# A change to a kernel

A Trainium2 kernel in raw Bass. Each change is traced through the code before it is run; then its result is given, and at the end why.

## The inputs

From the reference program:

~~~python
kernel_name = 'mk_dlrm_tower_d1_rec_r8_5de726'
~~~

The reference program's inputs, by name, type and shape:

~~~text
dense_ctx: float32 [1024, 16]
ids: int32 [1024, 32]
tbl_0: float32 [125000, 64]
tbl_1: float32 [125000, 64]
tbl_2: float32 [12500, 64]
tbl_3: float32 [1250, 64]
tbl_4: float32 [1000, 64]
tbl_5: float32 [1000, 64]
tbl_6: float32 [12500, 64]
tbl_7: float32 [1000, 64]
tbl_8: float32 [1250, 64]
tbl_9: float32 [1250, 64]
tbl_10: float32 [125000, 64]
tbl_11: float32 [12500, 64]
tbl_12: float32 [1250, 64]
tbl_13: float32 [1000, 64]
tbl_14: float32 [12500, 64]
tbl_15: float32 [1250, 64]
tbl_16: float32 [1250, 64]
tbl_17: float32 [1250, 64]
tbl_18: float32 [1000, 64]
tbl_19: float32 [1250, 64]
tbl_20: float32 [1250, 64]
tbl_21: float32 [1250, 64]
tbl_22: float32 [1250, 64]
tbl_23: float32 [1000, 64]
tbl_24: float32 [1000, 64]
tbl_25: float32 [1000, 64]
tbl_26: float32 [1250, 64]
tbl_27: float32 [12500, 64]
tbl_28: float32 [12500, 64]
tbl_29: float32 [1250, 64]
tbl_30: float32 [12500, 64]
tbl_31: float32 [1250, 64]
W_top1: float32 [512, 512]
b_top1: float32 [512]
W_top2: float32 [512, 256]
b_top2: float32 [256]
W_top3: float32 [256, 1]
L0_rec_kernel: float32 [64, 496, 64]
~~~

## The kernel

This version passes the check below.

~~~python
from contextlib import ExitStack
import numpy as np
import concourse.bass as bass
from concourse import mybir
F32 = mybir.dt.float32
I32 = mybir.dt.int32
ALU = mybir.AluOpType
ACT = mybir.ActivationFunctionType
P = 128
BATCH, FIELDS, EMBED, DENSE = 1024, 32, 64, 16
HIDDEN1, HIDDEN2 = 512, 256
CHUNK = 256
CHUNKS = BATCH // CHUNK
SUBS = CHUNK // P
TILES = BATCH // P
COUPLES = FIELDS // 2
QUADS = FIELDS // 4
NQUAD = CHUNKS * QUADS
MT1, MT2 = HIDDEN1 // P, HIDDEN2 // P
W = 2 * CHUNK
def unit_list():
    units = []
    for k in range(QUADS):
        units.append((k, None, None))
        for m in (2 * k, 2 * k + 1):
            units += [(k, m, 2 * cp) for cp in range(k)]
    return units
UNITS = unit_list()
NU = len(UNITS)
NUNIT = CHUNKS * NU
FIRST_OF = [k * k for k in range(QUADS)]
BIL_RING, PROD_RING, IN_RING, GATHER_RING = 3, 10, 2, 6
BATCH_UNITS = 4
BATCHES = NUNIT // BATCH_UNITS
GROUP_BATCHES = 8
BANKS = 2
GROUPS = 2 * BANKS
REDUCE_LAG = 2
SEL_WIDTH = 30 + 32
K_DMA = 8
def block_list():
    blocks = [[], []]
    for k, m, c in UNITS:
        for i in range(2):
            for s in range(2):
                f = 4 * k
                if m is not None:
                    blocks[s].append((2 * m + s, 2 * (c + i), 2 * (c + i) + 1, None, None))
                elif i == 0:
                    blocks[s].append((f + 2 + s, f, f + 1, None, None))
                else:
                    blocks[s].append([(f + 2, f, f + 3, None, None), (f + 1, f, f + 2, None, None)][s])
    return blocks[0] + blocks[1]
BLOCKS = block_list()
NBLK = len(BLOCKS)
def slot_row(slot):
    s = slot % 64
    return slot // 64, 32 * (s % 4) + 2 * (s // 4)
def z_row(b, side):
    s, n = divmod(b, 2 * NU)
    u, i = divmod(n, 2)
    if UNITS[u][1] is not None:
        bank, row = slot_row(2 * u + s)
        return 2 * bank + i, row + side
    if i == 1 and side != s:
        bank, row = slot_row(2 * u + 1)
        return 2 * bank, row + side
    bank, row = slot_row(2 * u)
    return 2 * bank + (s if i == 0 else 0), row + (side if i == 0 else s)
FREE_ROWS = sorted({(g, r) for g in range(GROUPS) for r in range(P)}
                   - {z_row(b, side) for b in range(NBLK) for side in range(2)})
def dense_of(k, side):
    bank, row = slot_row(2 * FIRST_OF[k] + 1)
    return FREE_ROWS.index((2 * bank + 1, row + side))
def pair_index(i, j):
    return i * (2 * FIELDS - i - 1) // 2 + j - i - 1
def transpose_unit(n):
    q, k = divmod(n, QUADS)
    first = q * NU + FIRST_OF[k]
    return max(first - 3, q * NU + FIRST_OF[k - 1] + 1) if k else max(first - 3, 0)
TRANSPOSED_AT = [[n for n in range(NQUAD) if transpose_unit(n) == u] for u in range(NUNIT)]
PIECES = ["l1a", "l1b", "l2", "l3"]
PIECE_UNITS = [6, 10, 14, 18]
HEAD_AT = {(q + 1) * NU + u: (q, i) for q in range(CHUNKS - 1) for i, u in enumerate(PIECE_UNITS)}
def interaction_tower(nc, ids, tables, dense_rows, k_blocks, w1, b1, w2, b2, w3, ident, selector, y):
    ctx = ExitStack()
    with ctx:
        def sb(name, shape, dt=F32):
            return ctx.enter_context(nc.sbuf_tensor(name, shape, dt))
        def pb(name, shape):
            return ctx.enter_context(nc.psum_tensor(name, shape, F32))
        def sem(name):
            return ctx.enter_context(nc.semaphore(name))
        ids_sb = sb("ids_sb", [P, TILES, FIELDS], I32)
        ident_sb = sb("ident_sb", [P, P])
        sel_sb = sb("sel_sb", [P, SEL_WIDTH])
        b1_sb = sb("b1_sb", [P, MT1])
        b2_sb = sb("b2_sb", [P, MT2])
        w1_sb = sb("w1_sb", [P, GROUPS, HIDDEN1])
        w2_sb = sb("w2_sb", [P, MT1, HIDDEN2])
        w3_sb = sb("w3_sb", [P, MT2])
        k_sb = sb("k_sb", [P, 2 * NU, P])
        gathered = sb("gathered", [P, GATHER_RING, SUBS, 2 * P])
        emb = sb("emb", [P, 2, COUPLES, CHUNK])
        prod = sb("prod", [P, PROD_RING, 2, W])
        inner = sb("inner", [P, IN_RING, W])
        z_sb = sb("z_sb", [P, BANKS, W])
        h1_sb = sb("h1_sb", [P, MT1, CHUNK])
        h2_sb = sb("h2_sb", [P, MT2, CHUNK])
        y_sb = sb("y_sb", [P, TILES])
        bil = [pb(f"bil{i}", [P, 2, W]) for i in range(BIL_RING)]
        z_ps = pb("z_ps", [P, W])
        side_ps = pb("side_ps", [P, W])
        ids_loaded = sem("ids_loaded")
        consts_loaded = sem("consts_loaded")
        head_loaded = sem("head_loaded")
        k_loaded = [sem(f"k_loaded{k}") for k in range(QUADS)]
        quad_gathered = [sem(f"quad_gathered{i}") for i in range(GATHER_RING)]
        quad_transposed = sem("quad_transposed")
        emb_kept = sem("emb_kept")
        unit_done = sem("unit_done")
        unit_multiplied = sem("unit_multiplied")
        batch_reduced = sem("batch_reduced")
        inner_cleared = sem("inner_cleared")
        dense_placed = [sem(f"dense_placed{i}") for i in range(IN_RING)]
        z_copied = sem("z_copied")
        head_done = sem("head_done")
        head_kept = sem("head_kept")
        y_stored = sem("y_stored")
        block = ctx.enter_context(nc.Block())
        def batch_of(unit):
            return unit // BATCH_UNITS
        def inner_unit(n):
            q, k = divmod(n, QUADS)
            return q * NU + FIRST_OF[k]
        @block.sync
        def _(sp):
            sp.dma_start(ids_sb[:, :, :], ids.rearrange("(p t) f -> p t f", p=P)).then_inc(ids_loaded, 16)
            def load_k(k):
                for first in range(2 * k * k, 2 * (k + 1) * (k + 1), K_DMA):
                    last = min(first + K_DMA, 2 * (k + 1) * (k + 1))
                    for s in range(2):
                        sp.dma_start(k_sb[s * EMBED:(s + 1) * EMBED, first:last, :].rearrange("p n h -> p (n h)"),
                                     k_blocks[:, (s * 2 * NU + first) * P:(s * 2 * NU + last) * P])\
                          .then_inc(k_loaded[k], 16)
            def place_dense(n):
                q, k = divmod(n, QUADS)
                if n < IN_RING:
                    sp.wait_ge(inner_cleared, 1)
                else:
                    sp.wait_ge(batch_reduced, batch_of(inner_unit(n - IN_RING)) + 1)
                for s in range(2):
                    sp.dma_start(inner[s * EMBED:s * EMBED + 1, n % IN_RING, CHUNK:W],
                                 dense_rows[dense_of(k, s):dense_of(k, s) + 1, q * CHUNK:(q + 1) * CHUNK])\
                      .then_inc(dense_placed[n % IN_RING], 16)
            load_k(0)
            sp.dma_start(ident_sb[:, :], ident).then_inc(consts_loaded, 16)
            sp.dma_start(sel_sb[:, :], selector).then_inc(consts_loaded, 16)
            for n in range(IN_RING):
                place_dense(n)
            for k in range(1, 4):
                load_k(k)
            for k in range(4, QUADS):
                sp.wait_ge(emb_kept, k - 3)
                load_k(k)
            sp.dma_start(w1_sb[:, :, :], w1.rearrange("(g p) n -> p g n", p=P)).then_inc(head_loaded, 16)
            sp.dma_start(w2_sb[:, :, :], w2.rearrange("(g p) n -> p g n", p=P)).then_inc(head_loaded, 16)
            sp.dma_start(w3_sb[:, :], w3).then_inc(head_loaded, 16)
            sp.dma_start(b1_sb[:, :], b1).then_inc(head_loaded, 16)
            sp.dma_start(b2_sb[:, :], b2).then_inc(head_loaded, 16)
            for n in range(IN_RING, NQUAD):
                place_dense(n)
            sp.wait_ge(head_kept, CHUNKS * (MT1 + MT2 + 1))
            sp.dma_start(y.rearrange("(p t) o -> p (t o)", p=P), y_sb[:, :]).then_inc(y_stored, 16)
            sp.wait_ge(y_stored, 16)
        @block.gpsimd
        def _(pool):
            pool.wait_ge(ids_loaded, 16)
            for n in range(NQUAD):
                q, k = divmod(n, QUADS)
                if n >= GATHER_RING:
                    pool.wait_ge(quad_transposed, n - GATHER_RING + 1)
                for f in range(4):
                    for t in range(SUBS):
                        field = 4 * k + f
                        pool.indirect_dma_start(
                            gathered[:, n % GATHER_RING, t, f * EMBED:(f + 1) * EMBED], None, tables[field],
                            bass.IndirectOffsetOnAxis(ap=ids_sb[:, q * SUBS + t, field:field + 1], axis=0),
                        ).then_inc(quad_gathered[n % GATHER_RING], 16)
        @block.scalar
        def _(act):
            def keep_quad(n):
                q, k = divmod(n, QUADS)
                act.wait_ge(quad_transposed, n + 1)
                if q >= 2:
                    act.wait_ge(unit_multiplied, (q - 1) * NU)
                act.activation(emb[:, q % 2, 2 * k:2 * k + 2, :].rearrange("p c b -> p (c b)"), side_ps[:, :],
                               ACT.Copy).then_inc(emb_kept, 1)
            def copy_z(q, g):
                act.wait_ge(batch_reduced, (q * BANKS + g + 1) * GROUP_BATCHES)
                if q:
                    act.wait_ge(head_done, (q - 1) * len(PIECES) + 2)
                act.activation(z_sb[:, g, :], z_ps[:, :], ACT.Copy).then_inc(z_copied, 1)
            def keep_head(q, i, banks):
                act.wait_ge(head_done, q * len(PIECES) + i + 1)
                if PIECES[i] in ("l1a", "l1b"):
                    for j in range(2):
                        n = 2 * i + j
                        act.activation(h1_sb[:, n, :], banks[:, j * CHUNK:(j + 1) * CHUNK], ACT.Relu,
                                       bias=b1_sb[:, n:n + 1]).then_inc(head_kept, 1)
                elif PIECES[i] == "l2":
                    for n in range(MT2):
                        act.activation(h2_sb[:, n, :], banks[:, n * CHUNK:(n + 1) * CHUNK], ACT.Relu,
                                       bias=b2_sb[:, n:n + 1]).then_inc(head_kept, 1)
                else:
                    act.activation(y_sb[:, q * SUBS:(q + 1) * SUBS], banks[:, 0:SUBS], ACT.Copy).then_inc(head_kept, 1)
            for u in range(NUNIT):
                for n in TRANSPOSED_AT[u]:
                    keep_quad(n)
                if u == min(HEAD_AT):
                    act.wait_ge(head_loaded, 16 * 5)
                if u in HEAD_AT:
                    keep_head(*HEAD_AT[u], side_ps)
                done = u - REDUCE_LAG
                if done >= 0 and (done + 1) % (BATCH_UNITS * GROUP_BATCHES) == 0:
                    copy_z(done // NU, done % NU // (BATCH_UNITS * GROUP_BATCHES))
            copy_z(CHUNKS - 1, BANKS - 1)
            for i in range(len(PIECES)):
                keep_head(CHUNKS - 1, i, bil[i % BIL_RING][:, 0, :])
        @block.vector
        def _(dve):
            dve.memset(inner[:, :, CHUNK:W], 0.0).then_inc(inner_cleared, 1)
            for u in range(NUNIT):
                q, (k, m, c) = u // NU, UNITS[u % NU]
                x_y, out, e = bil[u % BIL_RING], prod[:, u % PROD_RING, :, :], emb[:, q % 2, :, :]
                dve.wait_ge(unit_done, u + 1)
                if u >= PROD_RING:
                    dve.wait_ge(batch_reduced, batch_of(u - PROD_RING) + 1)
                if m is None:
                    n = q * QUADS + k
                    a, b = 2 * k, 2 * k + 1
                    if n >= IN_RING:
                        dve.wait_ge(batch_reduced, batch_of(inner_unit(n - IN_RING)) + 1)
                    dve.tensor_tensor(out[:, 0, :].rearrange("p (j b) -> p j b", j=2), x_y[:, :, 0:CHUNK],
                                      e[:, a:a + 1, :].to_broadcast([P, 2, CHUNK]), ALU.mult)
                    dve.tensor_tensor(inner[EMBED:P, n % IN_RING, 0:CHUNK], x_y[EMBED:P, 0, CHUNK:W],
                                      e[EMBED:P, b, :], ALU.mult)
                    dve.tensor_tensor(inner[0:EMBED, n % IN_RING, 0:CHUNK], x_y[0:EMBED, 1, CHUNK:W],
                                      e[0:EMBED, a, :], ALU.mult).then_inc(unit_multiplied, 1)
                else:
                    both = e[:, c:c + 2, :].rearrange("p c b -> p (c b)").unsqueeze(1)
                    dve.tensor_tensor(out, x_y[:, :, :], both.to_broadcast([P, 2, W]), ALU.mult)\
                       .then_inc(unit_multiplied, 1)
        @block.tensor
        def _(pe):
            def transpose_quad(u, n):
                pe.wait_ge(quad_gathered[n % GATHER_RING], 16 * 4 * SUBS * (n // GATHER_RING + 1))
                if n:
                    pe.wait_ge(emb_kept, n)
                pieces = kept_before(u)
                if pieces:
                    pe.wait_ge(head_kept, pieces)
                for c in range(2):
                    for t in range(SUBS):
                        last = pe.transpose(side_ps[:, c * CHUNK + t * P:c * CHUNK + (t + 1) * P],
                                            gathered[:, n % GATHER_RING, t, c * P:(c + 1) * P], ident_sb[:, :])
                last.then_inc(quad_transposed, 1)
            def kept_count(q, i):
                return q * (MT1 + MT2 + 1) + [0, 2, 4, 6][i]
            def kept_before(u):
                at = [HEAD_AT[v] for v in HEAD_AT if v < u]
                return max((kept_count(q, i) + (1 if PIECES[i] == "l3" else 2) for q, i in at), default=0)
            def bilinear(u):
                q, (k, m, c) = u // NU, UNITS[u % NU]
                if u % NU == FIRST_OF[k]:
                    if q == 0:
                        pe.wait_ge(k_loaded[k], 32 * -(-(4 * k + 2) // K_DMA))
                    pe.wait_ge(emb_kept, q * QUADS + k + 1)
                if u >= BIL_RING:
                    pe.wait_ge(unit_multiplied, u - BIL_RING + 1)
                out, e = bil[u % BIL_RING], emb[:, q % 2, :, :]
                for i in range(2):
                    n = 2 * (u % NU) + i
                    for s in range(2):
                        rows = slice(s * EMBED, (s + 1) * EMBED)
                        if m is not None:
                            j = m
                        elif i == 0:
                            j = 2 * k + 1
                        else:
                            j = 2 * k + 1 if s == 0 else 2 * k
                        last = pe.matmul(out[:, s, i * CHUNK:(i + 1) * CHUNK], k_sb[rows, n, :], e[rows, j, :],
                                         start=True, stop=True)
                last.then_inc(unit_done, 1)
            def reduce_batch(b):
                pe.wait_ge(unit_multiplied, (b + 1) * BATCH_UNITS)
                if b and b % GROUP_BATCHES == 0:
                    pe.wait_ge(z_copied, b // GROUP_BATCHES)
                for u in range(b * BATCH_UNITS, (b + 1) * BATCH_UNITS):
                    q, (k, m, _) = u // NU, UNITS[u % NU]
                    for i in range(2):
                        slot = 2 * (u % NU) + i
                        _, row = slot_row(slot)
                        col, r = row // 32, row % 32
                        moving = prod[:, u % PROD_RING, i, :]
                        if m is None and i == 1:
                            n = q * QUADS + k
                            pe.wait_ge(dense_placed[n % IN_RING], 32 * (n // IN_RING + 1))
                            moving = inner[:, n % IN_RING, :]
                        last = pe.matmul(z_ps[32 * col:32 * (col + 1), :], sel_sb[:, 30 - r:62 - r], moving,
                                         start=r == 0, stop=r == 30, tile_position=(0, 32 * col))
                last.then_inc(batch_reduced, 1)
            def z_rows(g):
                return z_sb[:, g // 2, (g % 2) * CHUNK:(g % 2 + 1) * CHUNK]
            def head(q, i, bank):
                done = q * (MT1 + MT2 + 1)
                if PIECES[i] in ("l1a", "l1b"):
                    pe.wait_ge(z_copied, (q + 1) * BANKS)
                    for j in range(2):
                        n = 2 * i + j
                        for g in range(GROUPS):
                            last = pe.matmul(bank[:, j * CHUNK:(j + 1) * CHUNK], w1_sb[:, g, n * P:(n + 1) * P],
                                             z_rows(g), start=g == 0, stop=g == GROUPS - 1)
                elif PIECES[i] == "l2":
                    pe.wait_ge(head_kept, done + MT1)
                    for n in range(MT2):
                        for g in range(MT1):
                            last = pe.matmul(bank[:, n * CHUNK:(n + 1) * CHUNK], w2_sb[:, g, n * P:(n + 1) * P],
                                             h1_sb[:, g, :], start=g == 0, stop=g == MT1 - 1)
                else:
                    pe.wait_ge(head_kept, done + MT1 + MT2)
                    for t in range(SUBS):
                        for g in range(MT2):
                            last = pe.matmul(bank[:, t:t + 1], h2_sb[:, g, t * P:(t + 1) * P], w3_sb[:, g:g + 1],
                                             start=g == 0, stop=g == MT2 - 1)
                last.then_inc(head_done, 1)
            def side_head(u):
                q, i = HEAD_AT[u]
                if u == min(HEAD_AT):
                    pe.wait_ge(head_loaded, 16 * 5)
                quads = sum(len(TRANSPOSED_AT[v]) for v in range(u + 1))
                pe.wait_ge(emb_kept, quads)
                if kept_before(u):
                    pe.wait_ge(head_kept, kept_before(u))
                head(q, i, side_ps)
            pe.wait_ge(consts_loaded, 32)
            for u in range(NUNIT):
                for n in TRANSPOSED_AT[u]:
                    transpose_quad(u, n)
                bilinear(u)
                done = u - REDUCE_LAG
                if done >= 0 and (done + 1) % BATCH_UNITS == 0:
                    reduce_batch(batch_of(done))
                if u in HEAD_AT:
                    side_head(u)
            reduce_batch(BATCHES - 1)
            pe.wait_ge(unit_multiplied, NUNIT)
            for i in range(len(PIECES)):
                head(CHUNKS - 1, i, bil[i % BIL_RING][:, 0, :])
def kernel(**inputs):
    import concourse.bacc as bacc
    from concourse.bass_utils import run_bass_kernel_spmd
    get = {k: np.asarray(v) for k, v in inputs.items()}
    k = get["L0_rec_kernel"]
    k_blocks = np.empty((EMBED, NBLK, 2, EMBED), k.dtype)
    order = np.full((GROUPS, P), -1, np.int64)
    for b, (j, above, below, _, _) in enumerate(BLOCKS):
        for s, i in enumerate((above, below)):
            pair = pair_index(min(i, j), max(i, j))
            k_blocks[:, b, s] = k[:, pair] if i < j else k[:, pair].T
            order[z_row(b, s)] = pair
    order[order < 0] = FIELDS * (FIELDS - 1) // 2 + np.arange(DENSE)
    selector = np.zeros((P, SEL_WIDTH), np.float32)
    for s in range(2):
        selector[s * EMBED:(s + 1) * EMBED, SEL_WIDTH - 32 + s] = 1.0
    dense = get["dense_ctx"].reshape(P, TILES, DENSE).transpose(2, 1, 0).reshape(DENSE, BATCH)
    arrays = {
        "ids": get["ids"],
        "dense_rows": dense,
        "k_blocks": k_blocks.reshape(EMBED, -1),
        "w1": get["W_top1"][order.ravel()],
        "b1": get["b_top1"].reshape(MT1, P).T,
        "w2": get["W_top2"],
        "b2": get["b_top2"].reshape(MT2, P).T,
        "w3": get["W_top3"].reshape(MT2, P).T,
        "ident": np.eye(P, dtype=np.float32),
        "selector": selector,
    }
    arrays |= {f"tbl_{f}": get[f"tbl_{f}"] for f in range(FIELDS)}
    arrays = {f"in_{name}": np.ascontiguousarray(a) for name, a in arrays.items()}
    nc = bacc.Bacc("TRN2", target_bir_lowering=False, num_devices=1)
    aps = {name[3:]: nc.dram_tensor(name, a.shape, mybir.dt.from_np(a.dtype), kind="ExternalInput").ap()
           for name, a in arrays.items()}
    y = nc.dram_tensor("out_y", (BATCH, 1), F32, kind="ExternalOutput").ap()
    tables = [aps.pop(f"tbl_{f}") for f in range(FIELDS)]
    interaction_tower(nc, tables=tables, y=y, **aps)
    r = run_bass_kernel_spmd(nc, [arrays], core_ids=[0])
    return r.results[0]["out_y"]
~~~

## The check

Each version is built for the chip and then run in the instruction-level simulator with its race detector on. The run must end, and the outputs must be finite and agree with the reference within bounds. A version can fail by a data race, a semaphore race, a deadlock, NaN or inf, wrong values, a read of memory that it has not written, or a refusal by the build. The simulator fills memory that was never written with NaN and refuses most reads of bytes that still belong to an earlier tile.

## Change 1, to the kernel above

~~~diff
--- before.py
+++ after.py
@@ -9,15 +9,16 @@
 P = 128
 BATCH, FIELDS, EMBED, DENSE = 1024, 32, 64, 16
 HIDDEN1, HIDDEN2 = 512, 256
-CHUNK = 256
-CHUNKS = BATCH // CHUNK
-SUBS = CHUNK // P
+WIDTHS = [256, 256, 256, 256]
+CHUNKS = len(WIDTHS)
+FROM = [sum(WIDTHS[:q]) for q in range(CHUNKS)]
+CHUNK = max(WIDTHS)
 TILES = BATCH // P
 COUPLES = FIELDS // 2
 QUADS = FIELDS // 4
 NQUAD = CHUNKS * QUADS
 MT1, MT2 = HIDDEN1 // P, HIDDEN2 // P
-W = 2 * CHUNK
+BANK = 512
 def unit_list():
     units = []
     for k in range(QUADS):
@@ -29,10 +30,10 @@
 NU = len(UNITS)
 NUNIT = CHUNKS * NU
 FIRST_OF = [k * k for k in range(QUADS)]
-BIL_RING, PROD_RING, IN_RING, GATHER_RING = 3, 10, 2, 6
-BATCH_UNITS = 4
+BIL_RING, PROD_RING, IN_RING, GATHER_RING = 3, 12, 4, 6
+BATCH_UNITS = 8
 BATCHES = NUNIT // BATCH_UNITS
-GROUP_BATCHES = 8
+GROUP_BATCHES = 32 // BATCH_UNITS
 BANKS = 2
 GROUPS = 2 * BANKS
 REDUCE_LAG = 2
@@ -80,8 +81,13 @@
     return max(first - 3, q * NU + FIRST_OF[k - 1] + 1) if k else max(first - 3, 0)
 TRANSPOSED_AT = [[n for n in range(NQUAD) if transpose_unit(n) == u] for u in range(NUNIT)]
 PIECES = ["l1a", "l1b", "l2", "l3"]
-PIECE_UNITS = [6, 10, 14, 18]
+PIECE_UNITS = [5, 9, 13, 17]
 HEAD_AT = {(q + 1) * NU + u: (q, i) for q in range(CHUNKS - 1) for i, u in enumerate(PIECE_UNITS)}
+USES = []
+for _u in range(NUNIT):
+    USES += [("quad", n) for n in TRANSPOSED_AT[_u]] + [("unit", _u)]
+BANKS_OF = {use: at % BIL_RING for at, use in enumerate(USES)}
+BEFORE = {use: USES[at - BIL_RING] for at, use in enumerate(USES) if at >= BIL_RING}
 def interaction_tower(nc, ids, tables, dense_rows, k_blocks, w1, b1, w2, b2, w3, ident, selector, y):
     ctx = ExitStack()
     with ctx:
@@ -100,17 +106,17 @@
         w2_sb = sb("w2_sb", [P, MT1, HIDDEN2])
         w3_sb = sb("w3_sb", [P, MT2])
         k_sb = sb("k_sb", [P, 2 * NU, P])
-        gathered = sb("gathered", [P, GATHER_RING, SUBS, 2 * P])
+        gathered = sb("gathered", [P, GATHER_RING, CHUNK // P, 2 * P])
         emb = sb("emb", [P, 2, COUPLES, CHUNK])
-        prod = sb("prod", [P, PROD_RING, 2, W])
-        inner = sb("inner", [P, IN_RING, W])
-        z_sb = sb("z_sb", [P, BANKS, W])
+        prod = sb("prod", [P, PROD_RING, 2, BANK])
+        inner = sb("inner", [P, IN_RING, 2, CHUNK])
+        z_sb = sb("z_sb", [P, BANKS, BANK])
         h1_sb = sb("h1_sb", [P, MT1, CHUNK])
         h2_sb = sb("h2_sb", [P, MT2, CHUNK])
         y_sb = sb("y_sb", [P, TILES])
-        bil = [pb(f"bil{i}", [P, 2, W]) for i in range(BIL_RING)]
-        z_ps = pb("z_ps", [P, W])
-        side_ps = pb("side_ps", [P, W])
+        bil = [pb(f"bil{i}", [P, 2, BANK]) for i in range(BIL_RING)]
+        z_ps = pb("z_ps", [P, BANK])
+        side_ps = pb("side_ps", [P, BANK])
         ids_loaded = sem("ids_loaded")
         consts_loaded = sem("consts_loaded")
         head_loaded = sem("head_loaded")
@@ -128,6 +134,8 @@
         head_kept = sem("head_kept")
         y_stored = sem("y_stored")
         block = ctx.enter_context(nc.Block())
+        def gathered_count(n):
+            return 16 * 4 * sum(WIDTHS[i // QUADS] // P for i in range(n % GATHER_RING, n + 1, GATHER_RING))
         def batch_of(unit):
             return unit // BATCH_UNITS
         def inner_unit(n):
@@ -150,8 +158,8 @@
                 else:
                     sp.wait_ge(batch_reduced, batch_of(inner_unit(n - IN_RING)) + 1)
                 for s in range(2):
-                    sp.dma_start(inner[s * EMBED:s * EMBED + 1, n % IN_RING, CHUNK:W],
-                                 dense_rows[dense_of(k, s):dense_of(k, s) + 1, q * CHUNK:(q + 1) * CHUNK])\
+                    sp.dma_start(inner[s * EMBED:s * EMBED + 1, n % IN_RING, 1, 0:WIDTHS[q]],
+                                 dense_rows[dense_of(k, s):dense_of(k, s) + 1, FROM[q]:FROM[q] + WIDTHS[q]])\
                       .then_inc(dense_placed[n % IN_RING], 16)
             load_k(0)
             sp.dma_start(ident_sb[:, :], ident).then_inc(consts_loaded, 16)
@@ -181,11 +189,11 @@
                 if n >= GATHER_RING:
                     pool.wait_ge(quad_transposed, n - GATHER_RING + 1)
                 for f in range(4):
-                    for t in range(SUBS):
+                    for t in range(WIDTHS[q] // P):
                         field = 4 * k + f
                         pool.indirect_dma_start(
                             gathered[:, n % GATHER_RING, t, f * EMBED:(f + 1) * EMBED], None, tables[field],
-                            bass.IndirectOffsetOnAxis(ap=ids_sb[:, q * SUBS + t, field:field + 1], axis=0),
+                            bass.IndirectOffsetOnAxis(ap=ids_sb[:, FROM[q] // P + t, field:field + 1], axis=0),
                         ).then_inc(quad_gathered[n % GATHER_RING], 16)
         @block.scalar
         def _(act):
@@ -194,26 +202,33 @@
                 act.wait_ge(quad_transposed, n + 1)
                 if q >= 2:
                     act.wait_ge(unit_multiplied, (q - 1) * NU)
-                act.activation(emb[:, q % 2, 2 * k:2 * k + 2, :].rearrange("p c b -> p (c b)"), side_ps[:, :],
-                               ACT.Copy).then_inc(emb_kept, 1)
+                w = WIDTHS[q]
+                banks = bil[BANKS_OF["quad", n]][:, :, 0:w].rearrange("p s (x b) -> p x s b", b=EMBED)
+                if w == CHUNK:
+                    out = emb[:, q % 2, 2 * k:2 * k + 2, :].rearrange("p c b -> p (c b)")
+                    out = out.rearrange("p (x s b) -> p x s b", s=2, b=EMBED)
+                else:
+                    out = emb[:, q % 2, 2 * k:2 * k + 2, 0:w].rearrange("p c (s b) -> p c s b", s=2)
+                act.activation(out, banks, ACT.Copy).then_inc(emb_kept, 1)
             def copy_z(q, g):
                 act.wait_ge(batch_reduced, (q * BANKS + g + 1) * GROUP_BATCHES)
                 if q:
                     act.wait_ge(head_done, (q - 1) * len(PIECES) + 2)
-                act.activation(z_sb[:, g, :], z_ps[:, :], ACT.Copy).then_inc(z_copied, 1)
+                act.activation(z_sb[:, g, 0:2 * WIDTHS[q]], z_ps[:, 0:2 * WIDTHS[q]], ACT.Copy).then_inc(z_copied, 1)
             def keep_head(q, i, banks):
                 act.wait_ge(head_done, q * len(PIECES) + i + 1)
+                w = WIDTHS[q]
                 if PIECES[i] in ("l1a", "l1b"):
                     for j in range(2):
                         n = 2 * i + j
-                        act.activation(h1_sb[:, n, :], banks[:, j * CHUNK:(j + 1) * CHUNK], ACT.Relu,
+                        act.activation(h1_sb[:, n, 0:w], banks[:, j * w:(j + 1) * w], ACT.Relu,
                                        bias=b1_sb[:, n:n + 1]).then_inc(head_kept, 1)
                 elif PIECES[i] == "l2":
                     for n in range(MT2):
-                        act.activation(h2_sb[:, n, :], banks[:, n * CHUNK:(n + 1) * CHUNK], ACT.Relu,
+                        act.activation(h2_sb[:, n, 0:w], banks[:, n * w:(n + 1) * w], ACT.Relu,
                                        bias=b2_sb[:, n:n + 1]).then_inc(head_kept, 1)
                 else:
-                    act.activation(y_sb[:, q * SUBS:(q + 1) * SUBS], banks[:, 0:SUBS], ACT.Copy).then_inc(head_kept, 1)
+                    act.activation(y_sb[:, FROM[q] // P:(FROM[q] + w) // P], banks[:, 0:w // P], ACT.Copy).then_inc(head_kept, 1)
             for u in range(NUNIT):
                 for n in TRANSPOSED_AT[u]:
                     keep_quad(n)
@@ -229,10 +244,12 @@
                 keep_head(CHUNKS - 1, i, bil[i % BIL_RING][:, 0, :])
         @block.vector
         def _(dve):
-            dve.memset(inner[:, :, CHUNK:W], 0.0).then_inc(inner_cleared, 1)
+            dve.memset(inner[:, :, 1, :], 0.0).then_inc(inner_cleared, 1)
             for u in range(NUNIT):
                 q, (k, m, c) = u // NU, UNITS[u % NU]
-                x_y, out, e = bil[u % BIL_RING], prod[:, u % PROD_RING, :, :], emb[:, q % 2, :, :]
+                w = WIDTHS[q]
+                x_y, e = bil[BANKS_OF["unit", u]], emb[:, q % 2, :, 0:w]
+                out = prod[:, u % PROD_RING, :, 0:2 * w]
                 dve.wait_ge(unit_done, u + 1)
                 if u >= PROD_RING:
                     dve.wait_ge(batch_reduced, batch_of(u - PROD_RING) + 1)
@@ -241,29 +258,41 @@
                     a, b = 2 * k, 2 * k + 1
                     if n >= IN_RING:
                         dve.wait_ge(batch_reduced, batch_of(inner_unit(n - IN_RING)) + 1)
-                    dve.tensor_tensor(out[:, 0, :].rearrange("p (j b) -> p j b", j=2), x_y[:, :, 0:CHUNK],
-                                      e[:, a:a + 1, :].to_broadcast([P, 2, CHUNK]), ALU.mult)
-                    dve.tensor_tensor(inner[EMBED:P, n % IN_RING, 0:CHUNK], x_y[EMBED:P, 0, CHUNK:W],
+                    dve.tensor_tensor(out[:, 0, :].rearrange("p (j b) -> p j b", j=2), x_y[:, :, 0:w],
+                                      e[:, a:a + 1, :].to_broadcast([P, 2, w]), ALU.mult)
+                    dve.tensor_tensor(inner[EMBED:P, n % IN_RING, 0, 0:w], x_y[EMBED:P, 0, w:2 * w],
                                       e[EMBED:P, b, :], ALU.mult)
-                    dve.tensor_tensor(inner[0:EMBED, n % IN_RING, 0:CHUNK], x_y[0:EMBED, 1, CHUNK:W],
+                    dve.tensor_tensor(inner[0:EMBED, n % IN_RING, 0, 0:w], x_y[0:EMBED, 1, w:2 * w],
                                       e[0:EMBED, a, :], ALU.mult).then_inc(unit_multiplied, 1)
-                else:
+                elif w == CHUNK:
                     both = e[:, c:c + 2, :].rearrange("p c b -> p (c b)").unsqueeze(1)
-                    dve.tensor_tensor(out, x_y[:, :, :], both.to_broadcast([P, 2, W]), ALU.mult)\
+                    dve.tensor_tensor(out, x_y[:, :, :], both.to_broadcast([P, 2, BANK]), ALU.mult)\
                        .then_inc(unit_multiplied, 1)
+                else:
+                    both = e[:, c:c + 2, :].unsqueeze(1)
+                    dve.tensor_tensor(out.rearrange("p j (c b) -> p j c b", c=2),
+                                      x_y[:, :, 0:2 * w].rearrange("p j (c b) -> p j c b", c=2),
+                                      both.to_broadcast([P, 2, 2, w]), ALU.mult).then_inc(unit_multiplied, 1)
         @block.tensor
         def _(pe):
-            def transpose_quad(u, n):
-                pe.wait_ge(quad_gathered[n % GATHER_RING], 16 * 4 * SUBS * (n // GATHER_RING + 1))
-                if n:
-                    pe.wait_ge(emb_kept, n)
-                pieces = kept_before(u)
-                if pieces:
-                    pe.wait_ge(head_kept, pieces)
+            def wait_banks(use):
+                kind, at = BEFORE.get(use, (None, 0))
+                if kind == "unit":
+                    pe.wait_ge(unit_multiplied, at + 1)
+                elif kind == "quad":
+                    pe.wait_ge(emb_kept, at + 1)
+            def transpose_quad(n):
+                pe.wait_ge(quad_gathered[n % GATHER_RING], gathered_count(n))
+                wait_banks(("quad", n))
+                tiles = WIDTHS[n // QUADS] // P
                 for c in range(2):
-                    for t in range(SUBS):
-                        last = pe.transpose(side_ps[:, c * CHUNK + t * P:c * CHUNK + (t + 1) * P],
-                                            gathered[:, n % GATHER_RING, t, c * P:(c + 1) * P], ident_sb[:, :])
+                    for t in range(tiles):
+                        for s in range(2):
+                            rows = slice(s * EMBED, (s + 1) * EMBED)
+                            at = (c * tiles + t) * EMBED
+                            last = pe.transpose(bil[BANKS_OF["quad", n]][:, s, at:at + EMBED],
+                                                gathered[rows, n % GATHER_RING, t, c * P:(c + 1) * P],
+                                                ident_sb[rows, rows])
                 last.then_inc(quad_transposed, 1)
             def kept_count(q, i):
                 return q * (MT1 + MT2 + 1) + [0, 2, 4, 6][i]
@@ -276,9 +305,9 @@
                     if q == 0:
                         pe.wait_ge(k_loaded[k], 32 * -(-(4 * k + 2) // K_DMA))
                     pe.wait_ge(emb_kept, q * QUADS + k + 1)
-                if u >= BIL_RING:
-                    pe.wait_ge(unit_multiplied, u - BIL_RING + 1)
-                out, e = bil[u % BIL_RING], emb[:, q % 2, :, :]
+                wait_banks(("unit", u))
+                w = WIDTHS[q]
+                out, e = bil[BANKS_OF["unit", u]], emb[:, q % 2, :, 0:w]
                 for i in range(2):
                     n = 2 * (u % NU) + i
                     for s in range(2):
@@ -289,7 +318,7 @@
                             j = 2 * k + 1
                         else:
                             j = 2 * k + 1 if s == 0 else 2 * k
-                        last = pe.matmul(out[:, s, i * CHUNK:(i + 1) * CHUNK], k_sb[rows, n, :], e[rows, j, :],
+                        last = pe.matmul(out[:, s, i * w:(i + 1) * w], k_sb[rows, n, :], e[rows, j, :],
                                          start=True, stop=True)
                 last.then_inc(unit_done, 1)
             def reduce_batch(b):
@@ -302,34 +331,37 @@
                         slot = 2 * (u % NU) + i
                         _, row = slot_row(slot)
                         col, r = row // 32, row % 32
-                        moving = prod[:, u % PROD_RING, i, :]
+                        moving = prod[:, u % PROD_RING, i, 0:2 * WIDTHS[q]]
                         if m is None and i == 1:
                             n = q * QUADS + k
                             pe.wait_ge(dense_placed[n % IN_RING], 32 * (n // IN_RING + 1))
-                            moving = inner[:, n % IN_RING, :]
-                        last = pe.matmul(z_ps[32 * col:32 * (col + 1), :], sel_sb[:, 30 - r:62 - r], moving,
+                            moving = inner[:, n % IN_RING, :, 0:WIDTHS[q]]
+                        out = z_ps[32 * col:32 * (col + 1), 0:2 * WIDTHS[q]]
+                        if m is None and i == 1:
+                            out = out.rearrange("p (h b) -> p h b", h=2)
+                        last = pe.matmul(out, sel_sb[:, 30 - r:62 - r], moving,
                                          start=r == 0, stop=r == 30, tile_position=(0, 32 * col))
                 last.then_inc(batch_reduced, 1)
-            def z_rows(g):
-                return z_sb[:, g // 2, (g % 2) * CHUNK:(g % 2 + 1) * CHUNK]
+            def z_rows(q, g):
+                return z_sb[:, g // 2, (g % 2) * WIDTHS[q]:(g % 2 + 1) * WIDTHS[q]]
             def head(q, i, bank):
-                done = q * (MT1 + MT2 + 1)
+                done, w = q * (MT1 + MT2 + 1), WIDTHS[q]
                 if PIECES[i] in ("l1a", "l1b"):
                     pe.wait_ge(z_copied, (q + 1) * BANKS)
                     for j in range(2):
                         n = 2 * i + j
                         for g in range(GROUPS):
-                            last = pe.matmul(bank[:, j * CHUNK:(j + 1) * CHUNK], w1_sb[:, g, n * P:(n + 1) * P],
-                                             z_rows(g), start=g == 0, stop=g == GROUPS - 1)
+                            last = pe.matmul(bank[:, j * w:(j + 1) * w], w1_sb[:, g, n * P:(n + 1) * P],
+                                             z_rows(q, g), start=g == 0, stop=g == GROUPS - 1)
                 elif PIECES[i] == "l2":
                     pe.wait_ge(head_kept, done + MT1)
                     for n in range(MT2):
                         for g in range(MT1):
-                            last = pe.matmul(bank[:, n * CHUNK:(n + 1) * CHUNK], w2_sb[:, g, n * P:(n + 1) * P],
-                                             h1_sb[:, g, :], start=g == 0, stop=g == MT1 - 1)
+                            last = pe.matmul(bank[:, n * w:(n + 1) * w], w2_sb[:, g, n * P:(n + 1) * P],
+                                             h1_sb[:, g, 0:w], start=g == 0, stop=g == MT1 - 1)
                 else:
                     pe.wait_ge(head_kept, done + MT1 + MT2)
-                    for t in range(SUBS):
+                    for t in range(w // P):
                         for g in range(MT2):
                             last = pe.matmul(bank[:, t:t + 1], h2_sb[:, g, t * P:(t + 1) * P], w3_sb[:, g:g + 1],
                                              start=g == 0, stop=g == MT2 - 1)
@@ -338,15 +370,13 @@
                 q, i = HEAD_AT[u]
                 if u == min(HEAD_AT):
                     pe.wait_ge(head_loaded, 16 * 5)
-                quads = sum(len(TRANSPOSED_AT[v]) for v in range(u + 1))
-                pe.wait_ge(emb_kept, quads)
                 if kept_before(u):
                     pe.wait_ge(head_kept, kept_before(u))
                 head(q, i, side_ps)
             pe.wait_ge(consts_loaded, 32)
             for u in range(NUNIT):
                 for n in TRANSPOSED_AT[u]:
-                    transpose_quad(u, n)
+                    transpose_quad(n)
                 bilinear(u)
                 done = u - REDUCE_LAG
                 if done >= 0 and (done + 1) % BATCH_UNITS == 0:
~~~

### Trace

**Step 1. The diff in order.**
- Constants: `CHUNK` becomes `WIDTHS = [256]*4` with `FROM = [0,256,512,768]`; `W` becomes `BANK = 512`.
- Rings: PROD 10→12, IN 2→4; `BATCH_UNITS` 4→8; `GROUP_BATCHES` = 4; `BATCHES` = 32.
- `PIECE_UNITS` becomes 5, 9, 13, 17; new `USES`, `BANKS_OF`, `BEFORE` share `bil` between quads and units.
- Tensors: `inner` is `[P,4,2,256]`, `prod` `[P,12,2,512]`; PSUM shapes are unchanged.
- `gathered_count`, dense placement and gather indices use widths.
- ACT: `keep_quad` reads `bil` through a 4-D view; `copy_z` and `keep_head` are sliced by `w`.
- DVE: `x_y` comes from `BANKS_OF`; the memset covers half 1 of `inner`; a new branch handles narrow chunks.
- PE: transposes become 64-row pieces into `bil`; `wait_banks` replaces the old waits; reduce and head use widths; `side_head` loses its `emb_kept` wait.

**Step 2. Space.** Bytes per partition: k_sb 65536, prod 49152, emb 32768, gathered 12288, w1 8192, inner 8192, w2, z and h1 4096 each, h2 2048, small tensors 1848. The total is 192312, about 188 KiB, under 208. PSUM: three `bil` of two banks, `z_ps` and `side_ps` make 8 banks. Both fit.

**Step 3. Bank ring.** `transpose_unit` for q=0 gives 0, 1, 2, 6, 13, 22, 33, 46; for n=8 it gives 61, then 65, 66. This is monotone. `USES` begins q0,u0,q1,u1,q2,u2,u3. q0 gets bil0, u0 bil1, q1 bil2, u1 bil0. u1 waits through `BEFORE` on q0: `emb_kept >= 1`. q2 waits on u0: `unit_multiplied >= 1`. u2 waits on q1: `emb_kept >= 2`. The previous owner of a bank is exactly three uses back, and each semaphore rises in order on one engine. The lines `pe.wait_ge(unit_multiplied, at + 1)` and `pe.wait_ge(emb_kept, at + 1)` cover both kinds.

**Step 4. Transpose layout.** Do the 64-row pieces land where `emb` expects them? The input is `gathered[rows, slot, t, c*P:(c+1)*P]`, [64,128]; the identity slice is the diagonal block on the same partitions; the output is [128,64]. It goes to column `(c*2+t)*64` of bank `s`. ACT reads `p x s b` with x=c*2+t (4 × 2 × 64) and writes flat position x*128 + s*64 + b = c*256 + t*128 + s*64 + b. That is field couple c, batch row t*128+s*64+b. For c=1,t=1,s=1: source bank 1, column 192; destination 448. The output view has the same shape, 512 elements, and every PSUM element read was written. The mapping holds.

**Step 5. Row tiles.** Pieces with s=0 and s=1 use different row groups and could run together. The Trainium skill's PSUM page says two row tiles writing one bank × quadrant collide. Here s selects the bank: `bil` is [P,2,512] fp32, 2 KiB for each s. Bilinear uses the same assignment, `out[:, s, ...]`. The next user of a bank waits for its reader. Matmuls complete in program order, so the increment on `last` covers all eight pieces.

**Step 6. Removed waits.** `transpose_quad` dropped `emb_kept n` and `head_kept`; both guarded `side_ps`, which transposes no longer write. `side_head` dropped `emb_kept` for the same reason. Does head against head remain guarded? `kept_before(u)` gives 2 at u=73, 4 at 77, 6 at 81, 7 at 133. Closed by `pe.wait_ge(head_kept, kept_before(u))`.

**Step 7. Product ring against batches of 8.** PE reduces batch b at u=8b+9. DVE needs batch b first at unit 8b+12. For b=0: reduce at u=9 waits `unit_multiplied >= 8`, which DVE reaches with no batch wait; unit 12 waits `batch_reduced >= 1`. For b=15: reduce at 129 needs 128 units; DVE unit 127 needs batch_of(115)+1 = 15, done earlier. Last: batch 30 at u=249, batch 31 after the loop. No cycle appears.

**Step 8. Inner ring.** Batch 0 holds units 0, 1 and 4, so n=0,1,2: three inner slots in one batch. A ring of 2 would have locked; IN_RING is 4. Batch 8 holds n=8,9,10, whose predecessors 4,5,6 lie in units 16,25,36, batches 2,3,4. `place_dense(8)` waits for 3, n=11 waits for batch_of(49)+1 = 7, and n=12 waits for 9 while its own unit 80 is in batch 10. `dense_placed[n%4]` reaches 32*(n//4+1) on each turn, and SP refills only after PE reduced the former use. `inner_cleared` precedes the first four placements, which cover all four slots, so PE is ordered after the memset through `dense_placed`. Half 1's remaining rows stay zero.

**Step 9. z group.** `b % 4 == 0` waits `z_copied, b//4`. PE reaches b=4 at u=41; ACT copies at u=33 after `batch_reduced >= 4`, which PE gives at u=33. Middle: b=16 at 137, copy at 129. The last in-loop copy is done=223, q=3, g=0; the final one waits 32. A group is 32 units or 64 slots, so each column's r runs 0 to 30 once, and `start=r == 0` opens it.

**Step 10. Head against copy.** Head l1a of q=0 at u=69 waits `z_copied >= 2`, given by ACT at u=65. `copy_z(1,0)` at ACT u=97 waits `head_done >= 2`, reached at PE u=73. At u=73, PE reduces batch 8 (z_copied 2, already there), then runs the head; ACT at 73 only keeps it. No crossed order.

**Step 11. Emb parity.** n=16 at u=125 waits `unit_multiplied >= 64`, all of chunk 0, before overwriting `emb[:,0]`. PE reads of chunk 0 precede those multiplies. DVE reads are ordered by `unit_done`, issued after PE's `emb_kept` wait.

**Step 12. Operand shapes.** The inner matmul moves [128,2,256] into `z_ps` viewed as [32,2,256], 512 columns in one bank. `x_y[EMBED:P, 0, w:2*w]` matches the old slice. The narrow branches never run. `gathered_count(n)` = 128*(n//6+1), the old number. Id columns FROM/128 = 0,2,4,6 match q*SUBS.

**Step 13. Tail.** `pe.wait_ge(unit_multiplied, NUNIT)` frees unit banks. The last quad, n=31 at u=238, was kept before bilinear(241). Piece l3 reuses bil0 after `head_kept` passes done+6, including l1a's two keeps.

**Step 14. Weighing.** No race, cycle or misplacement was found. The riskiest new access is the transpose into a shared `bil` bank, closed by `wait_banks(("quad", n))` and the per-s bank split. Residual doubt lies in how the builder treats the 64-row transpose and 4-D PSUM view. The forecast is a pass.

Verdict before the run: it passes the check (chance of passing: 88 in 100).

### Result

The version passed the check. It also gave the right result on a Trainium2 chip.

## Why change 1 passed

A near version deadlocked:

~~~text
DeadlockException: Deadlock detected!
simulate(): machine quiescent with 56 timeline(s) still parked — deadlock:
  core 0 I-1011: parked on SemWait { wait: SyncWait { sync_type: semaphore, id: 117, ant_name: Some("quad_transposed"), wait_mode: sem_ge_imm, wait_value: Some(5), wait_reg: None }, receive_overhead_ns: 8 }
  core 0 I-111: parked on SemWait { wait: SyncWait { sync_type: semaphore, id: 121, ant_name: Some("batch_reduced"), wait_mode: sem_ge_imm, wait_value: Some(1), wait_reg: None }, receive_overhead_ns: 0 }
[cut]
~~~

From that version to this one:

~~~diff
--- before.py
+++ after.py
@@ -31,5 +31,5 @@
 NUNIT = CHUNKS * NU
 FIRST_OF = [k * k for k in range(QUADS)]
-BIL_RING, PROD_RING, IN_RING, GATHER_RING = 3, 12, 2, 6
+BIL_RING, PROD_RING, IN_RING, GATHER_RING = 3, 12, 4, 6
 BATCH_UNITS = 8
 BATCHES = NUNIT // BATCH_UNITS
~~~

The place most likely to break is the `inner` ring once `BATCH_UNITS` is 8. Batch 0 covers units 0 to 7 and holds three diagonal units, 0, 1 and 4, so n = 0, 1, 2. `reduce_batch(0)` first waits `unit_multiplied` >= 8, so nothing in the batch is released before unit 7 is multiplied.

With `IN_RING` 2, DVE at unit 4 (n = 2) waits `batch_reduced` >= `batch_of(inner_unit(0)) + 1` = 1. PE cannot give that before unit 4 is multiplied. This is the cycle; the message's park on `batch_reduced` at 1 fits it, though it names no engine. `place_dense(2)` would wait for the same value.

The park on `quad_transposed` at 5 follows: PE transposes quad 3 (count 4), then unit 6 waits for unit 4 through `BEFORE`, so quad 4 never comes. The waiter is likely ACT in `keep_quad(4)` or Pool at n = 10.

`IN_RING` 4 keeps n = 0 to 3 free of that wait. n = 4 (unit 16) needs only batch 0. Batch 8 repeats the crowding with n = 8, 9, 10, whose former users sit in batches 2, 3, 4. The original had `IN_RING` 2 with batches of 4: unit 4 lies in batch 1. The deciding rule comes from the code: a slot's previous batch must close before the batch that reuses it.

The trace in hindsight. Step 8 decided it: it counts n=0,1,2 in batch 0 and says "A ring of 2 would have locked", which is what the near version did. Its other counts recompute: predecessors in units 16, 25, 36 (batches 2, 3, 4), 7 for n=11, 9 for n=12 with unit 80 in batch 10. Step 7's 8b+9 and 8b+12, step 2's 192312 bytes, step 3's transpose units and step 6's 2, 4, 6, 7 also hold. Step 14 ranks the shared `bil` bank as riskiest; the near run points to the `inner` ring instead. Its doubt about the 64-row transpose and the 4-D PSUM view is settled for this version by the build, the simulator and the chip run.

To carry over. When a change makes a batch larger and slots are released only when the batch completes, count the slots of each ring that one batch takes, most of all where its users crowd together as in units 0, 1 and 4. A ring smaller than that count makes the producer wait for a batch it must itself fill.
